# A change to a kernel

A Trainium2 kernel in raw Bass. Each change is traced through the code before it is run; then its result is given, and at the end why.

## The inputs

The reference program's inputs, by name, type and shape:

~~~text
L0_attn_a_x: float32 [8, 256, 512]
L0_attn_a_w_qkv: float32 [512, 768]
L0_attn_a_w_o: float32 [512, 512]
L0_attn_b_wq: float32 [512, 512]
L0_attn_b_wk: float32 [512, 128]
L0_attn_b_wv: float32 [512, 128]
L0_attn_b_wo: float32 [512, 512]
L0_ffn_gate_w: float32 [8, 512]
L0_ffn_base_w: float32 [512, 512]
L0_ffn_base_b: float32 [512]
L0_ffn_lora_A: float32 [8, 16, 512]
L0_ffn_lora_B: float32 [8, 512, 16]
~~~

## The kernel

This version passes the check below. Parts that the changes do not touch are left out, as marked.

~~~python
from contextlib import ExitStack
import concourse.bass as bass
from concourse import mybir
F32 = mybir.dt.float32
F32R = mybir.dt.float32r
U32 = mybir.dt.uint32
ALU = mybir.AluOpType
ACT = mybir.ActivationFunctionType
AX = mybir.AxisListType
P = 128
D = 512
NT = 16
NB = 8
NL = 2
SLOTS = NL * NB
LAST = 2 * SLOTS - 1
RING = 15
XR = 5
EPS = 1e-5
LOWEST = -3e38
SEMS = """axn oxn fxn at ft ah fh al fl nba nbf nga ngf nea nef npa npf nca ncf q0 q1 q2 qe0 qe1 qe2 sw0 sw1 sw2 rc0 rc1 rc2 rs0 rs1
rs2 ra0 ra1 ra2 rh0 rh1 rh2 rl0 rl1 rl2 vt ve st0 st1 st2 st3 sa m mz ml mt mc md0 md1 b ex sel pq pv oe0 oe1 xc
lc rp rd rr mu oh ol om ox fA fe fg fb fC fx xb mx mi mif gx gn w0 w1 te tw wf lw wt wh ll whi wlv wlp vz vinit half out0
out1 out2 out3 xq0 xq1 nmu nhi nlo xl0 xl1 x0_0 x0_1 x1 x2 x3 x4 c_id c_trig c_km c_kr kr c_mask c_bias c_iota wd0 wd1 wd2 wd3 wd4 wd5 wd6 wd7 wl0 wl1 wl2 wl3 wl4 wl5 wl6 wl7 wl8
wl9 wl10 wl11 wl12 wl13 wl14 wl15 wl16"""
class Waits:
    def __init__(self, e):
        self.e, self.passed = e, {}
    def wait_ge(self, sem, value):
        if value > self.passed.get(id(sem), 0):
            self.passed[id(sem)] = value
            self.e.wait_ge(sem, value)
def hybrid_block_kernel(nc, x_in, wqa, woa, wqb, wob, wg, wb, wl, bias_in, trig_in, kmask_in, krow_in, iden_in,
                        mask_in, iota_in, sums, mid, out):
    with ExitStack() as ctx:
        def sb(name, shape, dt):
            return ctx.enter_context(nc.sbuf_tensor(name, shape, dt))
        def pb(name, shape):
            return ctx.enter_context(nc.psum_tensor(name, shape, F32))
        X = sb("X", [P, 2 * XR, D], F32)
        Wst = sb("Wst", [P, 1536], F32)
        WQh = sb("WQh", [P, 4, 768], F32R)
        WQl = sb("WQl", [P, 4, 768], F32R)
        WOh = sb("WOh", [P, 4, D], F32R)
        WOl = sb("WOl", [P, 4, D], F32R)
        WG = sb("WG", [P, 4, 272], F32R)
        WBh = sb("WBh", [P, 4, D], F32R)
        WBl = sb("WBl", [P, 4, D], F32R)
        WLh = sb("WLh", [P, D], F32R)
        WLl = sb("WLl", [P, D], F32R)
        xn = sb("xn", [P, 2, D], F32)
        XH = sb("XH", [P, 4, D], F32R)
        XL = sb("XL", [P, 4, D], F32R)
        Qf = sb("Qf", [P, 6, 256], F32)
        Qs = sb("Qs", [P, 5, 256], F32)
        R = sb("R", [P, 9, 256], F32R)
        Rh = sb("Rh", [P, 4, 256], F32R)
        QK = sb("QK", [P, 4, 1536], F32R)
        V = sb("V", [P, 2, 2, 8, 32], F32)
        PT = sb("PT", [P, RING, 512], F32)
        EF = sb("EF", [P, 2, 2, 2, 128], F32)
        ND = sb("ND", [P, 2, 2, 2, 128], F32)
        Lc = sb("Lc", [P, 128], F32)
        OH = sb("OH", [P, 4, 2, 128], F32R)
        OL = sb("OL", [P, 4, 2, 128], F32R)
# ... lines 66 to 73 left out
        half = sb("half", [P, 2], F32)
        glo = sb("glo", [P, 2, 136], F32)
        mx = sb("mx", [P, 2, 8], F32)
        mi = sb("mi", [P, 2, 8], U32)
        gx = sb("gx", [P, 2], F32)
        gn = sb("gn", [P, 2], F32)
        wsel = sb("wsel", [P, 2, 2], F32)
        mif = sb("mif", [P, 2, 2], F32)
        tw = sb("tw", [P, 2, 2, 8], F32)
        wf = sb("wf", [P, 2, 8], F32)
        LH = sb("LH", [P, 256], F32R)
        LL = sb("LL", [P, 256], F32R)
# ... lines 86 to 88 left out
        iden = sb("iden", [P, 128], F32)
# ... lines 90 to 92 left out
        def queries(p, k):
            return QK[0:k, p % 4, 0:1024].rearrange("r (j q t) -> r j q t", j=4, q=2)
        def keys(p, k):
            return QK[0:k, p % 4, 1024:1536].rearrange("r (a q t) -> r a q t", a=2, q=2)
        SA = [pb(f"SA{i}", [P, 512]) for i in range(2)]
        SB = [pb(f"SB{i}", [P, 512]) for i in range(2)]
        T = [pb(f"T{i}", [P, 512]) for i in range(4)]
        S = {name: ctx.enter_context(nc.semaphore("s_" + name)) for name in SEMS.split()}
        def cols(dram, c, n):
            return dram[c * P:(c + 1) * P, 0:n]
        NL_ = Qs[:, 0:4, :].rearrange("p (o q) (j t) -> p o q j t", o=2, j=2)
# ... lines 104 to 117 left out
        def place(k):
            return k + 5 if 8 <= k < 12 else k - 4 if 12 <= k < 17 else k
        def split_low(e, w, k):
            w.wait_ge(S["whi"], place(k) + 1)
            e.tensor_tensor(wch[k][2], wland[k], wch[k][1].bitcast(F32), ALU.subtract).then_inc(
                S["wlv" if k < 4 else "wlp"], 1)
        def weight(w, k):
            if k < 4:
                w.wait_ge(S["wlv"], k + 1)
            else:
                w.wait_ge(S["wlp"], place(k) - 3)
        def x_free(w, c, n):
            if c == "a" and n // 2 != 1:
                for b in range(3):
                    w.wait_ge(S[f"q{b}"], n // 2)
            elif c == "f":
                for b in range(3):
                    w.wait_ge(S[f"q{b}"], 2)
                w.wait_ge(S["fb"], n - 1)
        def xi(c, n):
            return n % 2 + 2 * int(c == "f" or n // 2 == 1)
        def xt(n):
            return 2 * (n // 2 % XR) + n % 2
        def chunks(b):
            return slice(2 * b, 2 * b + 2) if b < 2 else slice(4, 5)
        def roped(b):
            return R[:, 2 * b:2 * b + 2, :] if b < 2 else R[:, 8:9, :]
        def trigs(i, b):
            return trig[:, i, :].unsqueeze(1).to_broadcast([P, 2 if b < 2 else 1, 256])
        def rope_rc(e, w, s, b):
            w.wait_ge(S["c_trig"], 16)
            w.wait_ge(S[f"qe{b}"], s + 1)
            if b < 2:
                for gg in range(4):
                    w.wait_ge(S[f"st{gg}"], 48 * s)
            else:
                w.wait_ge(S["rl2"], s)
            e.tensor_tensor(roped(b).bitcast(F32), Qf[:, chunks(b), :], trigs(0, b),
                            ALU.mult).then_inc(S[f"rc{b}"], 1)
        def rope_rs(e, w, s, b):
            w.wait_ge(S[f"sw{b}"], 32 * (s + 1))
            e.tensor_tensor(Qs[:, chunks(b), :], Qs[:, chunks(b), :], trigs(1, b), ALU.mult).then_inc(S[f"rs{b}"], 1)
        def rope_ra(e, w, s, b):
            w.wait_ge(S[f"rc{b}"], s + 1)
            w.wait_ge(S[f"rs{b}"], s + 1)
            r = roped(b).bitcast(F32)
            e.tensor_tensor(r, r, Qs[:, chunks(b), :], ALU.add).then_inc(S[f"ra{b}"], 1)
        def rope_rl(e, w, s, b):
            w.wait_ge(S[f"rh{b}"], s + 1)
            if b < 2:
                r = roped(b)
                e.tensor_tensor(r, r.bitcast(F32), Rh[:, chunks(b), :].bitcast(F32), ALU.subtract).then_inc(S[f"rl{b}"], 1)
            else:
                for a in range(2):
                    ins = e.scalar_tensor_tensor(Kl[:, a, :], R[:, 8, :].bitcast(F32), kmask[:, a:a + 1],
                                                 Kh[:, a, :].bitcast(F32), ALU.mult, ALU.subtract)
                ins.then_inc(S["rl2"], 1)
        def normalise(e, w, h):
            w.wait_ge(S["rr"], 32 * (h + 1))
            w.wait_ge(S["xc"], 16 * (h + 1))
            n = ND[:, 0, :, :, :].rearrange("p q j t -> p (q j t)")
            d = ND[:, 1, :, :, :].rearrange("p q j t -> p (q j t)")
            e.tensor_tensor(n, n, d, ALU.mult).then_inc(S["mu"], 1)
        def out_low(e, w, h):
            s, G = divmod(h, 2)
            w.wait_ge(S["oh"], h + 1)
            w.wait_ge(S["om"], 2 * s)
            w.wait_ge(S["ol"], h)
            c = slice(2 * G, 2 * G + 2)
            e.tensor_tensor(OL[:, c, :, :].rearrange("p j q t -> p q j t"), ND[:, 0, :, :, :],
                            OH[:, c, :, :].rearrange("p j q t -> p q j t").bitcast(F32),
                            ALU.subtract).then_inc(S["ol"], 1)
        block = ctx.enter_context(nc.Block())
        @block.sync
        def _(e):
            w = Waits(e)
            def wd(k):
                w.wait_ge(S["wlp"], {17: 13, 18: 13, 19: 14, 20: 15, 21: 16, 22: 17, 23: 17, 24: 18}[k])
                e.dma_start(wland[k], wch[k][0]).then_inc(S[f"wd{k - 17}"], 16)
            def sw(s, b):
                w.wait_ge(S[f"qe{b}"], s + 1)
                w.wait_ge(S[f"ra{b}"], s)
                e.dma_start(Qs[0:P:2, chunks(b), :], Qf[1:P:2, chunks(b), :]).then_inc(S[f"sw{b}"], 16)
                e.dma_start(Qs[1:P:2, chunks(b), :], Qf[0:P:2, chunks(b), :]).then_inc(S[f"sw{b}"], 16)
            def st(p, i):
                s, gg = divmod(p, 4)
                for b in ((0, 1), (2,), (0, 1, 2))[i]:
                    w.wait_ge(S[f"rl{b}" if i else f"rh{b}"], s + 1)
                w.wait_ge(S["b"], 6 * p - 18)
                rows, done = slice(32 * gg, 32 * gg + 32), S[f"st{gg}"]
# ... lines 208 to 216 left out
            def xc(h):
                w.wait_ge(S["oe0"], h + 1)
                w.wait_ge(S["oe1"], h + 1)
                w.wait_ge(S["rd"], 16 * h)
                e.dma_start(Lc[:, :], EF[1:P:8, :, :, :, :].rearrange("p o q j t -> p (o q j t)")).then_inc(S["lc"], 16)
                e.dma_start(ND[1:P:2, 0, :, :, :], EF[0:P:2, 1, :, :, :]).then_inc(S["xc"], 16)
            def xq(h, q):
                w.wait_ge(S[f"oe{q}"], h + 1)
                e.dma_start(NL_[1:P:2, 0, q, :, :], EF[0:P:2, 1, q, :, :]).then_inc(S[f"xq{q}"], 16)
                e.dma_start(NL_[0:P:2, 1, q, :, :], EF[1:P:2, 0, q, :, :]).then_inc(S[f"xq{q}"], 16)
            def rd(h):
                w.wait_ge(S["rp"], h + 1)
                w.wait_ge(S["rr"], 32 * h)
                e.dma_start(sums.rearrange("a (b c) -> (a b) c", c=128), Lc[:, :]).then_inc(S["rd"], 16)
            def rr(h):
                w.wait_ge(S["rd"], 16 * (h + 1))
                w.wait_ge(S["mu"], h)
                for o in range(2):
                    e.dma_start(ND[o:P:2, 1, :, :, :].rearrange("p q j t -> p (q j t)"), sums.rearrange(
                        "r (o x) -> o r x", o=2)[o].unsqueeze(1).to_broadcast([16, 4, 512])).then_inc(S["rr"], 16)
            def store(n):
                w.wait_ge(S["fx"], n + 1)
                w.wait_ge(S[f"out{n % 4}"], 16 * (n // 4))
                t = n % NT
                e.dma_start((out if n >= NT else mid)[t * P:(t + 1) * P, :], X[:, xt(n), :]).then_inc(S[f"out{n % 4}"], 16)
            def xl(s):
                for n in (2 * s - 2 * XR, 2 * s - 2 * XR + 1) + ((2 * s - NT, 2 * s - NT + 1) if s >= NB else ()):
                    w.wait_ge(S[f"out{n % 4}"], 16 * (n // 4 + 1))
                w.wait_ge(S[f"xl{s % 2}"], 16 * ((s - XR) // 2))
                t = s % NB
                e.dma_start(X[:, xt(2 * s):xt(2 * s) + 2, :], (mid if s >= NB else x_in)[256 * t:256 * t + 256, :].rearrange(
                    "(t p) d -> p t d", p=P)).then_inc(S[f"xl{s % 2}"], 16)
            def load(k):
                e.dma_start(wland[k], wch[k][0]).then_inc(S[f"wl{k}"], 16)
            def rows(b):
                e.dma_start(X[:, 2 * b:2 * b + 2, :],
                            x_in[256 * b:256 * b + 256, :].rearrange("(t p) d -> p t d", p=P)).then_inc(S[f"x{b}"], 16)
            for i in range(2):
                e.dma_start(X[:, i, :], x_in[P * i:P * i + P, :]).then_inc(S[f"x0_{i}"], 16)
            e.dma_start(iden[:, :], iden_in).then_inc(S["c_id"], 16)
            load(0); load(1); load(2); load(3)
            e.dma_start(trig[:, :, :].rearrange("p a t -> p (a t)"), trig_in).then_inc(S["c_trig"], 16)
# ... lines 259 to 318 left out
        def _(e):
            w = Waits(e)
            def front(c, n, t, free):
                w.wait_ge(S[c + "xn"], n + 1)
                w.wait_ge(S["c_id"], 16)
                if free[0]:
                    w.wait_ge(S[free[0]], free[1] + 1)
                for k in range(4):
                    ins = e.transpose(t[:, k * P:(k + 1) * P], xn[:, int(c == "f"), k * P:(k + 1) * P], iden[:, :])
                ins.then_inc(S[c + "t"], 1)
            def warm(n, c=256, t=SB[1]):
                w.wait_ge(S["vinit"], 1)
                for i in range(n):
                    e.matmul(t[:, 0:c], V[:, 0, 0, 0:4, :].rearrange("p g d -> p (g d)"),
                             V[:, :, :, :, :].rearrange("p s o g d -> p (s o g d)")[:, 0:c], start=True, stop=True,
                             skip_group_check=True)
            def qkv(s, b, k, t, free=("", 0)):
                weight(w, k if s < NB else 17 + k)
                w.wait_ge(S["al"], 2 * s + 2)
                if free[0]:
                    w.wait_ge(S[free[0]], free[1] + 1)
                for i in range(2):
                    o = t[:, i * 256:(i + 1) * 256]
                    r = slice(2, 4) if s == 1 else slice(0, 2)
                    xh, xl = XH[:, r, k * P:(k + 1) * P], XL[:, r, k * P:(k + 1) * P]
                    c = slice((2 * b + i) * P, (2 * b + i + 1) * P)
                    e.matmul(o, WQh[:, k, c], xh, start=(k == 0 and i == 0), stop=False, skip_group_check=True)
                    e.matmul(o, WQh[:, k, c], xl, start=False, stop=False, skip_group_check=True)
                    ins = e.matmul(o, WQl[:, k, c], xh, start=False, stop=(k == 3), skip_group_check=True)
                if k == 3:
                    ins.then_inc(S[f"q{b}"], 1)
            def vT(s, t, free):
                w.wait_ge(S["qe2"], s + 1)
                if free[0]:
                    w.wait_ge(S[free[0]], free[1] + 1)
                for q in range(2):
                    ins = e.transpose(t[:, q * P:(q + 1) * P], Qf[:, 5, q * P:(q + 1) * P], iden[:, :])
                ins.then_inc(S["vt"], 1)
            def A(p, i):
                s, gg = divmod(p, 4)
# ... lines 359 to 362 left out
                if i >= 2:
                    e.matmul(t[:, :], queries(p, 96)[:, i - 2, 1, :], QK[0:96, gg, 1024:1536], start=True, stop=True,
                             skip_group_check=True).then_inc(S["sa"], 1)
                    return
                for j in range(2):
                    ins = e.matmul(t[:, j * 256:(j + 1) * 256].rearrange("p (a k) -> p a k", a=2),
                                   queries(p, 96)[:, 2 * i + j, 0, :], keys(p, 96)[:, :, 0, :], start=True, stop=True,
                                   skip_group_check=True)
                ins.then_inc(S["sa"], 1)
            def M2(p, t, free):
                w.wait_ge(S["m"], 6 * p + 6)
                w.wait_ge(S["mz"], 1)
                if free[0]:
                    w.wait_ge(S[free[0]], free[1] + 1)
                e.transpose(t[:, 0:128], nm[:, p % 2, :, :].rearrange("p r m -> p (r m)"), iden[:, :]).then_inc(S["mt"], 1)
            def B(u, i):
                p, k = u // 2, 3 * u + i
                w.wait_ge(S[f"md{p % 2}"], 32 * (p // 2 + 1))
                w.wait_ge(S["kr"], 4)
                w.wait_ge(S["ex"], k - 1)
                e.matmul(SB[k % 2][:, :].rearrange("p (j q) -> p j q", j=4), keys(p, 100)[:, u % 2, i // 2, :],
                         queries(p, 100)[:, :, min(i, 1), :], start=True, stop=True,
                         skip_group_check=True).then_inc(S["b"], 1)
            def PV(h, t0, free0, t1, free1):
                s, G = divmod(h, 2)
                w.wait_ge(S["ex"], 12 * h + 12)
                w.wait_ge(S["sel"], 8 * h + 8)
                w.wait_ge(S["ve"], s + 1)
                w.wait_ge(S["vinit"], 1)
                for free in (free0, free1):
                    if free[0]:
                        w.wait_ge(S[free[0]], free[1] + 1)
                for i in range(3):
# ... lines 396 to 399 left out
                    if i == 0:
                        ins.then_inc(S["pq"], 1)
                ins.then_inc(S["pv"], 1)
            def oM(n, k, t, free=("", 0)):
                weight(w, 4 + k if n < NT else 21 + k)
                if n // 2 == SLOTS - 1 and k > 1:
                    w.wait_ge(S["nlo"], n % 2 + 1)
                else:
                    w.wait_ge(S["ol"], 2 * (n // 2) + 1 + k // 2)
                if free[0]:
                    w.wait_ge(S[free[0]], free[1] + 1)
# ... lines 411 to 414 left out
                if k == 3:
                    ins.then_inc(S["om"], 1)
            def fA(n, k, t, free=("", 0)):
                weight(w, 8 + k)
                w.wait_ge(S["fl"], n + 1)
                if free[0]:
                    w.wait_ge(S[free[0]], free[1] + 1)
                e.matmul(t[:, 0:272], XH[:, 2 + n % 2, k * P:(k + 1) * P], WG[:, k, :], start=(k == 0), stop=False,
                         skip_group_check=True)
                ins = e.matmul(t[:, 136:272], XL[:, 2 + n % 2, k * P:(k + 1) * P], WG[:, k, 0:136], start=False,
                               stop=(k == 3), skip_group_check=True)
                if k == 3:
                    ins.then_inc(S["fA"], 1)
            def fB(n, k, t, free=("", 0)):
                weight(w, 12 + k)
                w.wait_ge(S["fl"], n + 1)
                if free[0]:
                    w.wait_ge(S[free[0]], free[1] + 1)
                xh, xl = XH[:, 2 + n % 2, k * P:(k + 1) * P], XL[:, 2 + n % 2, k * P:(k + 1) * P]
                e.matmul(t[:, :], xh, WBh[:, k, :], start=(k == 0), stop=False, skip_group_check=True)
                e.matmul(t[:, :], xh, WBl[:, k, :], start=False, stop=False, skip_group_check=True)
                ins = e.matmul(t[:, :], xl, WBh[:, k, :], start=False, stop=False, skip_group_check=True)
                if k == 3:
                    ins.then_inc(S["fb"], 1)
            def fW(s, t, free):
                w.wait_ge(S["lw"], s + 1)
                if free[0]:
                    w.wait_ge(S[free[0]], free[1] + 1)
                for i in range(2):
                    ins = e.transpose(t[:, i * P:(i + 1) * P], glo[:, i, 0:128], iden[:, :])
                ins.then_inc(S["wt"], 1)
            def fC(n, t):
                weight(w, 16)
                w.wait_ge(S["ll"], n // 2 + 1)
                i = n % 2
                e.matmul(t[:, :], LH[:, i * P:(i + 1) * P], WLh[:, :], start=False, stop=False, skip_group_check=True)
                e.matmul(t[:, :], LH[:, i * P:(i + 1) * P], WLl[:, :], start=False, stop=False, skip_group_check=True)
                e.matmul(t[:, :], LL[:, i * P:(i + 1) * P], WLh[:, :], start=False, stop=True,
                         skip_group_check=True).then_inc(S["fC"], 1)
            warm(5); front("a", 0, T[2], ("", -1)); warm(1); front("a", 1, T[3], ("", -1)); warm(2)
            qkv(0, 2, 0, T[3], ("al", 1)); qkv(0, 2, 1, T[3]); qkv(0, 0, 0, T[0], ("", -1)); qkv(0, 2, 2, T[3])
            qkv(0, 2, 3, T[3]); qkv(0, 0, 1, T[0]); qkv(0, 0, 2, T[0]); vT(0, T[2], ("al", 0)); qkv(0, 0, 3, T[0])
            front("a", 2, T[3], ("qe2", 0)); qkv(0, 1, 0, T[1], ("", -1)); qkv(0, 1, 1, T[1]); qkv(0, 1, 2, T[1])
            qkv(0, 1, 3, T[1]); front("a", 3, T[2], ("ve", 0)); warm(2); qkv(1, 2, 0, T[3], ("al", 2))
            qkv(1, 2, 1, T[3]); qkv(1, 2, 2, T[3]); qkv(1, 2, 3, T[3]); qkv(1, 0, 0, T[0], ("qe0", 0))
            qkv(1, 0, 1, T[0]); qkv(1, 0, 2, T[0]); qkv(1, 0, 3, T[0]); qkv(1, 1, 0, T[1], ("qe1", 0))
            qkv(1, 1, 1, T[1]); warm(1); A(0, 0); A(0, 1); qkv(1, 1, 2, T[1]); A(0, 2); A(0, 3); qkv(1, 1, 3, T[1]); A(0, 4)
            warm(1); A(0, 5); warm(1); A(1, 0); M2(0, T[2], ("al", 3)); warm(1); A(1, 1); warm(1)
            A(1, 2); warm(1); A(1, 3); front("a", 4, T[2], ("ml", 0)); warm(1, 128); A(1, 4)
            warm(1); A(1, 5); warm(1); A(2, 0); M2(1, T[0], ("qe0", 1)); A(2, 1); warm(2); B(0, 0); B(0, 1)
            vT(1, T[2], ("al", 4)); front("a", 5, T[3], ("qe2", 1)); B(0, 2); A(2, 2)
            B(1, 0); A(2, 3); B(1, 1); A(2, 4); B(1, 2); A(2, 5); A(3, 0); M2(2, T[1], ("qe1", 1)); B(2, 0)
            B(2, 1); A(3, 1); B(2, 2); B(3, 0); A(3, 2); A(3, 3); B(3, 1); A(3, 4); B(3, 2)
            qkv(2, 0, 0, T[0], ("ml", 1)); B(4, 0); A(3, 5); B(4, 1); qkv(2, 0, 1, T[0]); qkv(2, 0, 2, T[0])
            B(4, 2); M2(3, T[3], ("al", 5)); B(5, 0); PV(0, T[1], ("ml", 2), T[2], ("ve", 1)); B(5, 1)
            qkv(2, 2, 0, T[3], ("ml", 3)); qkv(2, 2, 1, T[3]); A(4, 0); A(4, 1); qkv(2, 2, 2, T[3]); B(5, 2)
            qkv(2, 2, 3, T[3]); B(6, 0); A(4, 2); B(6, 1); A(4, 3); qkv(2, 0, 3, T[0]); B(6, 2)
            qkv(2, 1, 0, T[1], ("oe0", 0)); A(4, 4); A(4, 5); B(7, 0); B(7, 1); qkv(2, 1, 1, T[1]); A(5, 0)
            B(7, 2); M2(4, T[2], ("oe1", 0)); A(5, 1); qkv(2, 1, 2, T[1]); qkv(2, 1, 3, T[1]); A(5, 2); A(5, 3)
            PV(1, T[0], ("qe0", 2), T[2], ("ml", 4)); A(5, 4); A(5, 5); B(8, 0); A(6, 0); B(8, 1); A(6, 1)
            vT(2, T[2], ("oe1", 1)); B(8, 2); A(6, 2); M2(5, T[0], ("oe0", 1)); B(9, 0); A(6, 3)
            front("a", 6, T[2], ("ve", 2)); A(6, 4); B(9, 1); oM(1, 0, T[0], ("ml", 5)); B(9, 2); A(6, 5)
            A(7, 0); oM(1, 1, T[0]); B(10, 0); M2(6, T[1], ("qe1", 2)); A(7, 1); B(10, 1); B(10, 2)
            oM(0, 0, T[1], ("ml", 6)); B(11, 0); A(7, 2); oM(0, 1, T[1]); A(7, 3); B(11, 1); A(7, 4); B(11, 2)
# ... lines 479 to 600 left out
            B(117, 2); B(118, 0); B(118, 1); A(60, 2); A(60, 3); front("f", 26, T[0], ("ml", 59)); B(118, 2)
            B(119, 0); A(60, 4); front("f", 27, T[3], ("oe0", 28)); A(60, 5); A(61, 0); B(119, 1); B(119, 2)
            fA(26, 0, T[2], ("ox", 27)); fA(26, 1, T[2]); M2(60, T[1], ("oe1", 28)); A(61, 1); fA(26, 2, T[2])
            fA(26, 3, T[2]); fB(26, 0, T[0], ("fl", 26)); A(61, 2); fA(27, 0, T[3], ("fl", 27)); fA(27, 1, T[3])
            fA(27, 2, T[3]); fA(27, 3, T[3]); A(61, 3); PV(29, T[1], ("ml", 60), T[2], ("fg", 26)); A(61, 4)
            A(61, 5); B(120, 0); fB(26, 1, T[0]); B(120, 1); A(62, 0); fB(26, 2, T[0]); B(120, 2); A(62, 1)
            M2(61, T[3], ("fg", 27)); fW(13, T[2], ("oe1", 29)); B(121, 0); A(62, 2); fB(26, 3, T[0]); B(121, 1)
            A(62, 3); B(121, 2); fB(27, 0, T[1], ("oe0", 29)); A(62, 4); fC(26, T[0]); fB(27, 1, T[1]); A(62, 5)
            B(122, 0); B(122, 1); A(63, 0); fB(27, 2, T[1]); B(122, 2); M2(62, T[3], ("ml", 61)); A(63, 1)
            B(123, 0); fB(27, 3, T[1]); fC(27, T[1]); B(123, 1); A(63, 2); oM(28, 0, T[2], ("ll", 13))
            B(123, 2); oM(28, 1, T[2]); A(63, 3); A(63, 4); oM(29, 0, T[0], ("fx", 26)); B(124, 0); A(63, 5)
            B(124, 1); oM(29, 1, T[0]); oM(28, 2, T[2]); oM(28, 3, T[2]); B(124, 2); oM(29, 2, T[0])
            M2(63, T[3], ("ml", 62)); B(125, 0); B(125, 1); PV(30, T[1], ("fx", 27), T[2], ("ox", 28)); oM(29, 3, T[0])
            warm(1, t=SA[0]); B(125, 2); warm(1, t=SA[0]); B(126, 0); warm(2, t=SA[0]); front("f", 28, T[3], ("ml", 63))
            B(126, 1); warm(1, t=SA[0]); B(126, 2); B(127, 0); warm(1, t=SA[0]); B(127, 1)
            B(127, 2); fA(28, 0, T[0], ("ox", 29)); fA(28, 1, T[0]); fA(28, 2, T[0]); fA(28, 3, T[0])
            PV(31, T[1], ("oe0", 30), T[3], ("fl", 28)); front("f", 29, T[0], ("fg", 28))
            fB(28, 0, T[2], ("oe1", 30)); fB(28, 1, T[2]); fB(28, 2, T[2]); fA(29, 0, T[1], ("oe0", 31)); fA(29, 1, T[1])
            fA(29, 2, T[1]); fA(29, 3, T[1]); fB(28, 3, T[2]); oM(30, 0, T[3], ("oe1", 31)); oM(30, 1, T[3])
            oM(30, 2, T[3]); oM(30, 3, T[3]); oM(31, 0, T[1], ("fg", 29)); oM(31, 1, T[1]); oM(31, 2, T[1])
            oM(31, 3, T[1]); fB(29, 0, T[0], ("fl", 29)); front("f", 30, T[3], ("ox", 30)); fW(14, T[1], ("ox", 31))
            fB(29, 1, T[0]); fA(30, 0, T[1], ("ll", 14)); fA(30, 1, T[1]); fA(30, 2, T[1]); fA(30, 3, T[1])
            fB(29, 2, T[0]); front("f", 31, T[3], ("fl", 30)); fB(29, 3, T[0]); fC(28, T[2])
            fA(31, 0, T[3], ("fl", 31)); fA(31, 1, T[3]); fA(31, 2, T[3]); fA(31, 3, T[3]); fC(29, T[0])
            fB(30, 0, T[2], ("fx", 28)); fB(30, 1, T[2]); fB(30, 2, T[2]); fB(30, 3, T[2])
            fB(31, 0, T[0], ("fx", 29)); fB(31, 1, T[0]); fW(15, T[1], ("fg", 30)); fB(31, 2, T[0]); fB(31, 3, T[0])
            fC(30, T[2]); fC(31, T[0])
        @block.scalar
        def _(e):
            w = Waits(e)
            def copy(dst, src):
                return e.activation(dst, src, ACT.Copy)
            def high(c, n, t):
                w.wait_ge(S[c + "t"], n + 1)
                x_free(w, c, n)
                copy(XH[:, xi(c, n), :], t[:, :]).then_inc(S[c + "h"], 1)
            def wh(k):
                if k < 17:
                    w.wait_ge(S[f"wl{k}"], 16)
                else:
                    w.wait_ge(S[f"wd{k - 17}"], 16)
                if 17 <= k < 21:
                    for b in range(3):
                        w.wait_ge(S[f"q{b}"], 8)
                if 21 <= k:
                    w.wait_ge(S["om"], 16)
                copy(wch[k][1], wland[k]).then_inc(S["whi"], 1)
            def qe(s, b, t):
                w.wait_ge(S[f"q{b}"], s + 1)
                w.wait_ge(S[f"sw{b}"], 32 * s)
                w.wait_ge(S[f"rc{b}"], s)
                if b == 2:
                    w.wait_ge(S["vt"], s)
                copy(Qf[:, 2 * b:2 * b + 2, :].rearrange("p c t -> p (c t)"), t[:, :]).then_inc(S[f"qe{b}"], 1)
            def ve(s, t):
                w.wait_ge(S["vt"], s + 1)
                w.wait_ge(S["pv"], 2 * s - 2)
                w.wait_ge(S["vinit"], 1)
                copy(V[:, s % 2, :, :, 0:32:2],
                     t[:, 0:256].rearrange("p (q g d) -> p q g d", q=2, d=16)).then_inc(S["ve"], 1)
            def rh(s, b):
                w.wait_ge(S[f"ra{b}"], s + 1)
                for gg in range(4):
                    w.wait_ge(S[f"st{gg}"], 48 * s)
                if b < 2:
                    copy(Rh[:, 2 * b:2 * b + 2, :], R[:, 2 * b:2 * b + 2, :].bitcast(F32)).then_inc(S[f"rh{b}"], 1)
                else:
                    w.wait_ge(S["c_km"], 16)
                    for a in range(2):
                        ins = e.activation(Kh[:, a, :], R[:, 8, :].bitcast(F32), ACT.Identity, scale=kmask[:, a:a + 1])
                    ins.then_inc(S["rh2"], 1)
            def mc(p, t):
                w.wait_ge(S["mt"], p + 1)
                w.wait_ge(S[f"md{p % 2}"], 32 * (p // 2))
                copy(mT[:, p % 2, 0, :], t[0:16, 0:128]).then_inc(S["mc"], 1)
            def mr(p):
                w.wait_ge(S["mc"], p + 1)
                w.wait_ge(S["b"], 6 * p - 18)
                e.dma_start(QK[96:98, p % 4, 0:1024].bitcast(F32),
                            mT[:, p % 2, 0, :].bitcast(F32)).then_inc(S[f"md{p % 2}"], 16)
                w.wait_ge(S["ml"], p + 1)
                e.dma_start(QK[98:100, p % 4, 0:1024].bitcast(F32),
                            mT[:, p % 2, 1, :].bitcast(F32)).then_inc(S[f"md{p % 2}"], 16)
            def ex(u, i):
                k = 3 * u + i
                w.wait_ge(S["b"], k + 1)
                if k >= RING:
                    w.wait_ge(S["pv"], (k - RING) // 12 + 1)
                elif k < 6:
                    w.wait_ge(S["wlv"], 4)
                else:
                    w.wait_ge(S["wlp"], k - 5)
                e.activation(PT[:, k % RING, :], SB[k % 2][:, :], ACT.Exp, scale=0.25).then_inc(S["ex"], 1)
            def oe(h, q, t):
                w.wait_ge(S["pv" if q else "pq"], h + 1)
                w.wait_ge(S["xc"], 16 * h)
                w.wait_ge(S["lc"], 16 * h)
                w.wait_ge(S["kr"], 4)
                if h == LAST:
                    for b in range(3):
                        w.wait_ge(S[f"ra{b}"], SLOTS)
                else:
                    w.wait_ge(S["ol"], h)
                src = t[:, :].rearrange("p (j o t) -> p o j t", j=2, o=2)
                copy(EF[:, :, q, :, :], src)
                if h == LAST:
                    copy(NL_[:, :, q, :, :], src).then_inc(S[f"oe{q}"], 1)
                else:
                    copy(ND[:, 0, q, :, :], src[:, 0, :, :]).then_inc(S[f"oe{q}"], 1)
            def oh(h):
                s, G = divmod(h, 2)
                w.wait_ge(S["mu"], h + 1)
                w.wait_ge(S["om"], 2 * s)
                copy(OH[:, 2 * G:2 * G + 2, :, :].rearrange("p j q t -> p q j t"),
                     ND[:, 0, :, :, :]).then_inc(S["oh"], 1)
            def hq(h, q):
                s, G = divmod(h, 2)
                w.wait_ge(S["nmu"], q + 1)
                w.wait_ge(S["om"], 2 * s)
                copy(OH[:, 2 * G:2 * G + 2, q, :], NL_[:, 0, q, :, :]).then_inc(S["nhi"], 1)
            def norm(c, n):
                f, i, t = int(c == "f"), n % 2, xt(n)
                w.wait_ge(S["np" + c], n + 1)
                w.wait_ge(S[c + "t"], n)
                e.activation(nb[:, f, i:i + 1], nme[:, f, i:i + 1], ACT.Identity,
                             scale=rs[:, f, i:i + 1]).then_inc(S["nc" + c], 1)
                w.wait_ge(S["nc" + c], n + 1)
                e.activation(xn[:, f, :], X[:, t, :], ACT.Identity, bias=nb[:, f, i:i + 1],
                             scale=rs[:, f, i:i + 1]).then_inc(S[c + "xn"], 1)
            def krows():
                w.wait_ge(S["c_kr"], 16)
                for n in range(4):
                    copy(QK[96:100, n, 1024:1536],
                         ND[96:100, 0, :, :, :].rearrange("r q j t -> r (q j t)")).then_inc(S["kr"], 1)
            def fe(n, t):
                w.wait_ge(S["fA"], n + 1)
                w.wait_ge(S["wt"], n // 2)
                copy(glo[:, n % 2, :], t[:, 0:136]).then_inc(S["fe"], 1)
            def gate_exp(s):
                w.wait_ge(S["mi"], 2 * s + 2)
                w.wait_ge(S["tw"], s)
                for i in range(2):
                    e.activation(gx[:, i:i + 1], mx[:, i, 0:1], ACT.Exp, bias=mx[:, i, 1:2], scale=-1.0).then_inc(
                        S["gx"], 1)
                copy(mif[:, :, :], mi[:, :, 0:2]).then_inc(S["mif"], 1)
                w.wait_ge(S["gx"], 2 * s + 2)
                e.activation(gn[:, :], gx[:, :], ACT.Copy, bias=0.5, scale=0.5).then_inc(S["gn"], 1)
            def gw(s):
                w.wait_ge(S["w0"], s + 1)
                for i in range(2):
                    ins = e.activation(wsel[:, i, 1:2], gx[:, i:i + 1], ACT.Identity, scale=wsel[:, i, 0:1])
                ins.then_inc(S["w1"], 1)
            def lora_high(s, t):
                w.wait_ge(S["wt"], s + 1)
                w.wait_ge(S["fC"], 2 * s)
                copy(LH[:, :], t[:, 0:256]).then_inc(S["wh"], 1)
            norm("a", 0); wh(0); norm("a", 1); high("a", 0, T[2]); high("a", 1, T[3]); wh(1); wh(2); wh(3)
            qe(0, 2, T[3]); wh(4); norm("a", 2); ve(0, T[2]); qe(0, 0, T[0]); high("a", 2, T[3]); norm("a", 3)
            rh(0, 2); qe(0, 1, T[1]); high("a", 3, T[2]); wh(5); rh(0, 0); wh(6); wh(7); rh(0, 1); qe(1, 2, T[3]); wh(12)
            wh(13); wh(14); qe(1, 0, T[0]); wh(15); wh(16); norm("a", 4); krows(); qe(1, 1, T[1]); mc(0, T[2])
            mr(0); high("a", 4, T[2]); norm("a", 5); mc(1, T[0]); ex(0, 0); mr(1); ex(0, 1); ve(1, T[2]); ex(0, 2)
            rh(1, 2); ex(1, 0); wh(8); wh(9); wh(10); wh(11)
            ex(1, 1); ex(1, 2)
            rh(1, 0); high("a", 5, T[3]); mc(2, T[1]); ex(2, 0); ex(2, 1); mr(2); ex(2, 2); ex(3, 0); rh(1, 1)
            ex(3, 1); ex(3, 2); norm("a", 6); ex(4, 0); ex(4, 1); ex(4, 2); mc(3, T[3]); mr(3); oe(0, 0, T[1])
            oe(0, 1, T[2]); ex(5, 0); ex(5, 1); ex(5, 2); qe(2, 2, T[3]); ex(6, 0); ex(6, 1); qe(2, 0, T[0])
            ex(6, 2); ex(7, 0); ex(7, 1); ex(7, 2); mc(4, T[2]); qe(2, 1, T[1]); mr(4); oh(0); oe(1, 1, T[2])
            ex(8, 0); oe(1, 0, T[0]); ex(8, 1); ve(2, T[2]); mc(5, T[0]); ex(8, 2); ex(9, 0); mr(5); rh(2, 2)
            ex(9, 1); ex(9, 2); rh(2, 0); ex(10, 0); mc(6, T[1]); ex(10, 1); high("a", 6, T[2]); mr(6)
            ex(10, 2); ex(11, 0); norm("a", 7); ex(11, 1); oh(1); ex(11, 2); high("a", 7, T[3]); ex(12, 0)
            ex(12, 1); rh(2, 1); ex(12, 2); mc(7, T[3]); mr(7); norm("a", 8); oe(2, 0, T[1]); oe(2, 1, T[2])
            ex(13, 0); ex(13, 1); norm("f", 0); ex(13, 2); qe(3, 2, T[3]); ex(14, 0); ex(14, 1); norm("f", 1)
            high("f", 0, T[1]); ex(14, 2); ex(15, 0); high("f", 1, T[3]); ex(15, 1); mc(8, T[2]); ex(15, 2)
            fe(0, T[1]); mr(8); qe(3, 0, T[0]); fe(1, T[1]); oh(2); gate_exp(0); oe(3, 1, T[2]); gw(0)
            ex(16, 0); oe(3, 0, T[0]); ex(16, 1); ex(16, 2); rh(3, 2); ve(3, T[2]); mc(9, T[0]); ex(17, 0)
            ex(17, 1); mr(9); ex(17, 2); qe(3, 1, T[1]); lora_high(0, T[2]); rh(3, 0); ex(18, 0); mc(10, T[1])
            ex(18, 1); ex(18, 2); mr(10); high("a", 8, T[2]); ex(19, 0); norm("a", 9); oh(3); ex(19, 1)
            ex(19, 2); rh(3, 1); ex(20, 0); high("a", 9, T[3]); ex(20, 1); ex(20, 2); mc(11, T[3]); mr(11)
            oe(4, 0, T[1]); oe(4, 1, T[2]); ex(21, 0); ex(21, 1); norm("a", 10); ex(21, 2); norm("f", 2)
            qe(4, 2, T[3]); ex(22, 0); ex(22, 1); norm("f", 3); high("f", 2, T[1]); ex(22, 2); ex(23, 0)
# ... lines 781 to 855 left out
        def _(e):
            w = Waits(e)
            def split_low_v(k):
                split_low(e, w, k)
            def low(c, n, t):
                w.wait_ge(S[c + "h"], n + 1)
                x_free(w, c, n)
                e.tensor_tensor(XL[:, xi(c, n), :], t[:, :], XH[:, xi(c, n), :].bitcast(F32),
                                ALU.subtract).then_inc(S[c + "l"], 1)
            def stats(c, n):
                f, i, t = int(c == "f"), n % 2, xt(n)
# ... lines 867 to 873 left out
                else:
                    w.wait_ge(S[f"xl{s % 2}"], 16 * ((s - XR) // 2 + 1))
                e.bn_stats(st6[:, f, i, :], X[:, t, :]).then_inc(S["nb" + c], 1)
                w.wait_ge(S["nb" + c], n + 1)
# ... lines 878 to 883 left out
            def Am(p, i):
                k = 6 * p + i
                w.wait_ge(S["sa"], k + 1)
                w.wait_ge(S["mz"], 1)
                if i == 0:
# ... lines 889 to 891 left out
                for j in range(512 // n):
                    a, h, q = (j % 2, 2 * i + j // 2, 0) if i < 2 else (j, i - 2, 1)
                    x = SA[k % 2][:, j * n:(j + 1) * n]
                    ins = e.tensor_tensor_reduce(x, x, mask[:, 256 - n:256], 1.0, LOWEST, ALU.add, ALU.max,
                                                 nm[:, p % 2, 0, 8 * a + 2 * h + q:8 * a + 2 * h + q + 1])
                ins.then_inc(S["m"], 1)
            def ml(p, t):
                w.wait_ge(S["mc"], p + 1)
                e.tensor_tensor(mT[:, p % 2, 1, :], t[0:16, 0:128], mT[:, p % 2, 0, :].bitcast(F32),
                                ALU.subtract).then_inc(S["ml"], 1)
            def rc(s, b):
                rope_rc(e, w, s, b)
            def rs_(s, b):
                rope_rs(e, w, s, b)
            def ra(s, b):
                rope_ra(e, w, s, b)
            def rl(s, b):
                rope_rl(e, w, s, b)
            def rp(h):
                w.wait_ge(S["lc"], 16 * (h + 1))
                e.reciprocal(Lc[:, :], Lc[:, :]).then_inc(S["rp"], 1)
            def rq(h, q):
                w.wait_ge(S[f"xq{q}"], 32)
                e.reciprocal(NL_[:, 1, q, :, :], NL_[:, 1, q, :, :]).then_inc(S["rp"], 1)
            def mq(h, q):
                w.wait_ge(S["rp"], h + 1 + q)
                e.tensor_tensor(NL_[:, 0, q, :, :], NL_[:, 0, q, :, :], NL_[:, 1, q, :, :], ALU.mult).then_inc(S["nmu"], 1)
            def lq(h, q):
                G = h % 2
                w.wait_ge(S["nhi"], q + 1)
                e.tensor_tensor(OL[:, 2 * G:2 * G + 2, q, :], NL_[:, 0, q, :, :],
                                OH[:, 2 * G:2 * G + 2, q, :].bitcast(F32), ALU.subtract).then_inc(S["nlo"], 1)
            def mu(h):
                normalise(e, w, h)
            def ol(h):
                out_low(e, w, h)
            def ox(n, t):
                w.wait_ge(S["om"], n + 1)
                e.tensor_tensor(X[:, xt(n), :], t[:, :], X[:, xt(n), :], ALU.add).then_inc(S["ox"], 1)
            def fE(n, t):
                w.wait_ge(S["fe"], n + 1)
                e.tensor_tensor(glo[:, n % 2, :], t[:, 136:272], glo[:, n % 2, :], ALU.add).then_inc(S["fg"], 1)
            def fG(s):
                w.wait_ge(S["fg"], 2 * s + 2)
                w.wait_ge(S["w1"], s)
                for i in range(2):
                    e.max(mx[:, i, :], glo[:, i, 128:136]).then_inc(S["mx"], 1)
                for i in range(2):
                    w.wait_ge(S["mx"], 2 * s + i + 1)
                    e.max_index(mi[:, i, :], mx[:, i, :], glo[:, i, 128:136]).then_inc(S["mi"], 1)
            def gr(s):
                w.wait_ge(S["gn"], s + 1)
                e.reciprocal(wsel[:, :, 0], gn[:, :]).then_inc(S["w0"], 1)
                w.wait_ge(S["c_iota"], 16)
                w.wait_ge(S["mif"], s + 1)
                w.wait_ge(S["wf"], s)
                e.tensor_tensor(tw.rearrange("p i k x -> p (i k) x"), iota[:, :].unsqueeze(1).to_broadcast([P, 4, 8]),
                                mif.rearrange("p i k -> p (i k)").unsqueeze(2).to_broadcast([P, 4, 8]),
                                ALU.is_equal).then_inc(S["te"], 1)
            def lora_low(s, t):
                w.wait_ge(S["wh"], s + 1)
                w.wait_ge(S["fC"], 2 * s)
                e.tensor_tensor(LL[:, :], t[:, 0:256], LH[:, :].bitcast(F32), ALU.subtract).then_inc(S["ll"], 1)
            def fx(n, t):
                w.wait_ge(S["fC"], n + 1)
                w.wait_ge(S["xb"], n + 1)
                e.tensor_tensor(X[:, xt(n), :], t[:, :], X[:, xt(n), :], ALU.add).then_inc(S["fx"], 1)
            stats("a", 0); stats("a", 1); split_low_v(0); low("a", 0, T[2]); low("a", 1, T[3]); split_low_v(1)
            split_low_v(2); split_low_v(3); stats("a", 2); stats("a", 3); rc(0, 2); rc(0, 0); rs_(0, 2); ra(0, 2)
            low("a", 2, T[3]); rs_(0, 0); rl(0, 2); low("a", 3, T[2]); ra(0, 0); rc(0, 1); rs_(0, 1); ra(0, 1); rl(0, 0)
            rl(0, 1); stats("a", 4); stats("a", 5); Am(0, 0); Am(0, 1); Am(0, 2); Am(0, 3); Am(0, 4); Am(0, 5)
            Am(1, 0); Am(1, 1); ml(0, T[2]); Am(1, 2); Am(1, 3); Am(1, 4); Am(1, 5); low("a", 4, T[2]); Am(2, 0)
            ml(1, T[0]); Am(2, 1)
            Am(2, 2); Am(2, 3); rl(1, 2); Am(2, 4)
            Am(2, 5); ml(2, T[1]); Am(3, 0); stats("a", 6); Am(3, 1); stats("a", 7); Am(3, 2); low("a", 5, T[3]); Am(3, 3)
            Am(3, 4); Am(3, 5); stats("a", 8); ml(3, T[3]); Am(4, 0); Am(4, 1); rp(0); Am(4, 2); Am(4, 3)
            Am(4, 4); Am(4, 5); Am(5, 0); Am(5, 1); ml(4, T[2]); Am(5, 2); Am(5, 3); Am(5, 4); Am(5, 5)
            Am(6, 0); Am(6, 1); Am(6, 2); ml(5, T[0]); Am(6, 3); Am(6, 4); rp(1); Am(6, 5); rl(2, 2)
            ml(6, T[1]); Am(7, 0); Am(7, 1); Am(7, 2); low("a", 6, T[2]); Am(7, 3); Am(7, 4); stats("a", 9)
            Am(7, 5); low("a", 7, T[3]); ox(0, T[1]); stats("f", 0); ml(7, T[3]); ox(1, T[0]); stats("f", 1)
            Am(8, 0); Am(8, 1); rp(2); Am(8, 2); Am(8, 3); Am(8, 4); low("f", 0, T[1]); Am(8, 5); Am(9, 0)
            low("f", 1, T[3]); ml(8, T[2]); Am(9, 1); fE(0, T[1]); Am(9, 2); Am(9, 3); Am(9, 4); fE(1, T[1])
            fG(0); gr(0); Am(9, 5); Am(10, 0); Am(10, 1); Am(10, 2); ml(9, T[0]); rp(3); Am(10, 3); rl(3, 2)
            Am(10, 4); lora_low(0, T[2]); Am(10, 5); fx(0, T[3]); ml(10, T[1]); Am(11, 0); Am(11, 1)
            low("a", 8, T[2]); fx(1, T[0]); Am(11, 2); Am(11, 3); Am(11, 4); Am(11, 5); low("a", 9, T[3])
            ox(2, T[1]); stats("f", 2); ml(11, T[3]); stats("a", 10); stats("a", 11); ox(3, T[0]); stats("f", 3)
            Am(12, 0); Am(12, 1); rp(4); Am(12, 2); Am(12, 3); Am(12, 4); Am(12, 5); low("f", 2, T[1])
# ... lines 979 to 1025 left out
        def _(e):
            w = Waits(e)
            def power(c, n, m=1):
                f, i = int(c == "f"), n % 2
                w.wait_ge(S["ne" + c], n + m)
                w.wait_ge(S[c + "xn"], n + m - 2)
                e.tensor_tensor(rs[:, f, i:i + m], ve_[:, f, i:i + m], half[:, 0:m], ALU.pow).then_inc(S["np" + c], m)
            def addbias(n):
                w.wait_ge(S["c_bias"], 16)
                w.wait_ge(S["fxn"], n + 1)
                t = xt(n)
                e.tensor_tensor(X[:, t, :], X[:, t, :], bias[:, :], ALU.add).then_inc(S["xb"], 1)
            def causal(u, i):
                k = 3 * u + i
                blk = PT[:, k % RING, :].rearrange("p (j q) -> p j q", j=4)
                w.wait_ge(S["ex"], k + 1)
                e.affine_select(out=blk, in_=blk, compare_op=ALU.is_ge, fill=0.0, base=0,
                                pattern=[[0, 4], [1, 128]], channel_multiplier=-1).then_inc(S["sel"], 1)
            def rc(s, b):
                rope_rc(e, w, s, b)
            def rs_(s, b):
                rope_rs(e, w, s, b)
            def ra(s, b):
                rope_ra(e, w, s, b)
            def rl(s, b):
                rope_rl(e, w, s, b)
            def mu(h):
                normalise(e, w, h)
            def ol(h):
                out_low(e, w, h)
            def gt(s):
                w.wait_ge(S["te"], s + 1)
                w.wait_ge(S["w1"], s + 1)
                t4 = tw.rearrange("p i k x -> p (i k) x")
                e.tensor_tensor(t4, t4, wsel.rearrange("p i k -> p (i k)").unsqueeze(2).to_broadcast([P, 4, 8]),
                                ALU.mult).then_inc(S["tw"], 1)
            def fH(s):
                w.wait_ge(S["tw"], s + 1)
                w.wait_ge(S["wt"], s)
                e.tensor_tensor(wf[:, :, :], tw[:, :, 0, :], tw[:, :, 1, :], ALU.add).then_inc(S["wf"], 1)
                w.wait_ge(S["wf"], s + 1)
                lo = glo[:, :, 0:128].rearrange("p i (a r) -> p i a r", r=16)
                e.tensor_tensor(lo, lo, wf[:, :, :].unsqueeze(3).to_broadcast([P, 2, 8, 16]),
                                ALU.mult).then_inc(S["lw"], 1)
            def clear():
                e.memset(nm[:, :, :, :], 0.0).then_inc(S["mz"], 1)
                e.memset(V[:, :, :, :, :], 1.0).then_inc(S["vinit"], 1)
            def split_low_p(k):
                w.wait_ge(S["wlv"], 4)
                if k > 4:
                    for b in range(3):
                        w.wait_ge(S[f"rl{b}"], 1)
                split_low(e, w, k)
            e.memset(half[:, :], -0.5).then_inc(S["half"], 1)
            w.wait_ge(S["half"], 1)
            clear()
            power("a", 0); power("a", 1); power("a", 2); split_low_p(4); power("a", 3); split_low_p(5); split_low_p(6)
# ... lines 1083 to 1150 left out
_IN = ["x", "wqa", "woa", "wqb", "wob", "wg", "wb", "wl", "bias", "trig", "kmask", "krow", "iden", "mask", "iota"]
def kernel(L0_attn_a_x, L0_attn_a_w_qkv, L0_attn_a_w_o, L0_attn_b_wq, L0_attn_b_wk, L0_attn_b_wv,
# ... lines 1153 to 1156 left out
    def lay(w):
        w = np.asarray(w)
        q = w[:, 0:512].reshape(512, 4, 2, 4, 8, 2).transpose(0, 3, 1, 2, 4, 5).reshape(512, 512)
        return np.ascontiguousarray(np.concatenate([q, w[:, 512:768]], axis=1))
    def lay_o(w):
        w = np.asarray(w).reshape(2, 4, 2, 2, 16, 512).transpose(0, 2, 1, 4, 3, 5)
        return np.ascontiguousarray(w.reshape(512, 512))
# ... lines 1164 to 1192 left out
    args = [nc.dram_tensor("in_" + n, arrays[n].shape, mybir.dt.from_np(arrays[n].dtype),
                           kind="ExternalInput").ap() for n in _IN]
    out = nc.dram_tensor("out_0", (2048, 512), F32, kind="ExternalOutput").ap()
    sums = nc.dram_tensor("sums", (16, 1024), F32, kind="Internal").ap()
    mid = nc.dram_tensor("mid", (2048, 512), F32, kind="Internal").ap()
# ... lines 1198 to 1201 left out
~~~

## The check

Each version is built for the chip and then run in the instruction-level simulator with its race detector on. The run must end, and the outputs must be finite and agree with the reference within bounds. A version can fail by a data race, a semaphore race, a deadlock, NaN or inf, wrong values, a read of memory that it has not written, or a refusal by the build. The simulator fills memory that was never written with NaN and refuses most reads of bytes that still belong to an earlier tile.

## Change 1, to the kernel above

~~~diff
--- before.py
+++ after.py
@@ -451,6 +451,42 @@
                 e.matmul(t[:, :], LH[:, i * P:(i + 1) * P], WLl[:, :], start=False, stop=False, skip_group_check=True)
                 e.matmul(t[:, :], LL[:, i * P:(i + 1) * P], WLh[:, :], start=False, stop=True,
                          skip_group_check=True).then_inc(S["fC"], 1)
+            def upper_lower(x, y, swap, stat, mov, start, stop):
+                r0, r1 = slice(0, 64), slice(64, 128)
+                a, b = (y, x) if swap else (x, y)
+                sa, sb_ = (stat[1], stat[0]) if swap else stat
+                e.matmul(a[:, :], sa[r0, :], mov[r0, :], start=start, stop=stop, skip_group_check=True)
+                return e.matmul(b[:, :], sb_[r1, :], mov[r1, :], start=start, stop=stop, skip_group_check=True)
+            def last_fB(swap, x, y):
+                w.wait_ge(S["fl"], 32)
+                for k in range(4):
+                    weight(w, 12 + k)
+                    xh = [XH[:, 2 + i, k * P:(k + 1) * P] for i in range(2)]
+                    xl = [XL[:, 2 + i, k * P:(k + 1) * P] for i in range(2)]
+                    upper_lower(x, y, swap, xh, WBh[:, k, :], k == 0 and not swap, False)
+                    upper_lower(x, y, swap, xh, WBl[:, k, :], False, False)
+                    upper_lower(x, y, swap, xl, WBh[:, k, :], False, False)
+            def last_fW(t, u):
+                w.wait_ge(S["lw"], 16)
+                for i in range(2):
+                    e.transpose(t[:, i * 64:(i + 1) * 64], glo[0:64, i, 0:128], iden[0:64, 0:64])
+                    ins = e.transpose(u[:, i * 64:(i + 1) * 64], glo[64:128, i, 0:128], iden[64:128, 64:128])
+                ins.then_inc(S["wt"], 1)
+            def apart(t, u):
+                e.matmul(t[:, :], WLh[0:64, 0:128], WLl[0:64, :], start=True, stop=True, skip_group_check=True)
+                e.matmul(u[:, :], WLh[64:128, 0:128], WLl[64:128, :], start=True, stop=True, skip_group_check=True)
+            def last_fC(x, y, t, u):
+                weight(w, 16)
+                w.wait_ge(S["ll"], 16)
+                lh = [LH[:, i * P:(i + 1) * P] for i in range(2)]
+                ll = [LL[:, i * P:(i + 1) * P] for i in range(2)]
+                for swap in (True, False):
+                    upper_lower(x, y, swap, lh, WLh[:, :], False, False)
+                    upper_lower(x, y, swap, lh, WLl[:, :], False, False)
+                    ins = upper_lower(x, y, swap, ll, WLh[:, :], False, not swap)
+                    if swap:
+                        apart(t, u)
+                ins.then_inc(S["fC"], 2)
             warm(5); front("a", 0, T[2], ("", -1)); warm(1); front("a", 1, T[3], ("", -1)); warm(2)
             qkv(0, 2, 0, T[3], ("al", 1)); qkv(0, 2, 1, T[3]); qkv(0, 0, 0, T[0], ("", -1)); qkv(0, 2, 2, T[3])
             qkv(0, 2, 3, T[3]); qkv(0, 0, 1, T[0]); qkv(0, 0, 2, T[0]); vT(0, T[2], ("al", 0)); qkv(0, 0, 3, T[0])
@@ -622,9 +658,10 @@
             fB(29, 1, T[0]); fA(30, 0, T[1], ("ll", 14)); fA(30, 1, T[1]); fA(30, 2, T[1]); fA(30, 3, T[1])
             fB(29, 2, T[0]); front("f", 31, T[3], ("fl", 30)); fB(29, 3, T[0]); fC(28, T[2])
             fA(31, 0, T[3], ("fl", 31)); fA(31, 1, T[3]); fA(31, 2, T[3]); fA(31, 3, T[3]); fC(29, T[0])
-            fB(30, 0, T[2], ("fx", 28)); fB(30, 1, T[2]); fB(30, 2, T[2]); fB(30, 3, T[2])
-            fB(31, 0, T[0], ("fx", 29)); fB(31, 1, T[0]); fW(15, T[1], ("fg", 30)); fB(31, 2, T[0]); fB(31, 3, T[0])
-            fC(30, T[2]); fC(31, T[0])
+            w.wait_ge(S["fx"], 30)
+            w.wait_ge(S["fg"], 32)
+            last_fB(False, T[2], T[0]); last_fW(T[1], T[3]); last_fB(True, T[2], T[0])
+            last_fC(T[2], T[0], T[1], T[3])
         @block.scalar
         def _(e):
             w = Waits(e)
@@ -753,7 +790,13 @@
             def lora_high(s, t):
                 w.wait_ge(S["wt"], s + 1)
                 w.wait_ge(S["fC"], 2 * s)
-                copy(LH[:, :], t[:, 0:256]).then_inc(S["wh"], 1)
+                if s == SLOTS - 1:
+                    for r in range(2):
+                        ins = copy(LH.rearrange("r (i h t) -> r i h t", i=2, h=2)[:, :, r, :],
+                                   (T[1], T[3])[r][:, 0:128].rearrange("r (i t) -> r i t", i=2))
+                    ins.then_inc(S["wh"], 1)
+                else:
+                    copy(LH[:, :], t[:, 0:256]).then_inc(S["wh"], 1)
             norm("a", 0); wh(0); norm("a", 1); high("a", 0, T[2]); high("a", 1, T[3]); wh(1); wh(2); wh(3)
             qe(0, 2, T[3]); wh(4); norm("a", 2); ve(0, T[2]); qe(0, 0, T[0]); high("a", 2, T[3]); norm("a", 3)
             rh(0, 2); qe(0, 1, T[1]); high("a", 3, T[2]); wh(5); rh(0, 0); wh(6); wh(7); rh(0, 1); qe(1, 2, T[3]); wh(12)
@@ -951,7 +994,15 @@
             def lora_low(s, t):
                 w.wait_ge(S["wh"], s + 1)
                 w.wait_ge(S["fC"], 2 * s)
-                e.tensor_tensor(LL[:, :], t[:, 0:256], LH[:, :].bitcast(F32), ALU.subtract).then_inc(S["ll"], 1)
+                if s == SLOTS - 1:
+                    for r in range(2):
+                        ins = e.tensor_tensor(LL.rearrange("r (i h t) -> r i h t", i=2, h=2)[:, :, r, :],
+                                              (T[1], T[3])[r][:, 0:128].rearrange("r (i t) -> r i t", i=2),
+                                              LH.rearrange("r (i h t) -> r i h t", i=2, h=2)[:, :, r, :].bitcast(F32),
+                                              ALU.subtract)
+                    ins.then_inc(S["ll"], 1)
+                else:
+                    e.tensor_tensor(LL[:, :], t[:, 0:256], LH[:, :].bitcast(F32), ALU.subtract).then_inc(S["ll"], 1)
             def fx(n, t):
                 w.wait_ge(S["fC"], n + 1)
                 w.wait_ge(S["xb"], n + 1)
~~~

### Trace

1. Hunks, in order.
- Tensor queue, new helpers: `upper_lower` (K=64 matmuls, rows 0:64 into bank a, rows 64:128 into bank b), `last_fB`, `last_fW` (64-row transposes, increments `wt`), `apart` (dummy matmuls), `last_fC` (increments `fC` by 2).
- Tensor schedule: the old `fB`/`fW`/`fC` calls for 30, 31 and slot 15 go. In come waits `fx`>=30 and `fg`>=32 and the new calls on T[2], T[0], T[1], T[3].
- Scalar: `lora_high(15)` copies T[1] and T[3] into LH in two pieces.
- Vector: `lora_low(15)` does the same into LL.

2. Which token tile lands in which bank? `last_fB(False, T[2], T[0])` has x=T[2], y=T[0], `xh[0]`=XH[:,2] (n=30), `xh[1]`=XH[:,3] (n=31). Without swap: a=x with stat[0], rows 0:64; b=y with stat[1], rows 64:128. With swap: a=y with stat[1], rows 0:64; b=x with stat[0], rows 64:128. So T[2] gets both halves of n=30 and T[0] both halves of n=31. Each of xh*WBh, xh*WBl, xl*WBh appears for every k and half, matching the removed terms. The readers `fx(30)` and `fx(31)` are called in left-out lines; the removed `fC(30, T[2]); fC(31, T[0])` fixes those banks.

3. Start flags. `k == 0 and not swap` is True only on the first pair, once for T[2] and once for T[0]. Each clears its own 2 KiB bank over all four quadrants (M=128). Every later matmul there has start False: swap pass, and all of `last_fC`. No partial sum is reset, and all 512 columns are set by the first write.

4. Bank release. Before T[2] and T[0] are overwritten, `fx(28)` and `fx(29)` must have read them; `w.wait_ge(S["fx"], 30)` covers both. T[1] last held fA(30) and T[3] fA(31). Each is read first by `fe`, then by `fE`, which waits on `fe` and increments `fg`; `fg`>=32 covers both banks.

5. Does moving these waits earlier make a cycle? `fx(29)` needs fC=30, from `fC(29, T[0])`, issued before. `fg`=32 needs `fE(31)`, hence `fe(31)`, hence fA(31), also issued before; `fe(31)` waits `wt`>=15, given by fW(14). The vector tail order is left out, but in the old code fW(15) came after a wait on fx 30 and itself needs `lw` 16, which follows `fG(15)` and fg 32. So neither increment can sit behind `lora_low(15)`. Nothing printed that precedes them needs fB(30) or later. No cycle.

6. Removed increments: `fb` no longer reaches 31 and 32. The printed waiter is `x_free`: `w.wait_ge(S["fb"], n - 1)`, whose largest trip, n=31, asks 30. fB(29,3) supplies 30. Satisfied. `stats` is partly left out and is not guessed at.

7. `fC`: 30 after `fC(29)`, then 32 in one step. `fx(30)` asks 31, `fx(31)` asks 32, `lora_high(15)` and `lora_low(15)` ask 30. All are met; n=30 merely starts later. A step other than 1 also occurs in `power`, through `then_inc(..., m)`. The increment rides the last T[0] matmul; is T[2]'s complete then? The Trainium skill's TensorE page states that matmuls in different row tiles still complete in program order, so one increment on the last suffices. The same argument covers `wt` on the second T[3] transpose.

8. Two row tiles in one bank at once? The Trainium skill's PSUM page says different row tiles must not write one bank together, and software must keep them apart. Within a pass the top tile writes one bank and the bottom tile the other. The mapping flips twice.
First flip: the last two matmuls of pass False are T[2] (top) and T[0] (bottom). Next come transposes T[1] top, T[3] bottom, T[1] top, T[3] bottom, then T[0] top and T[2] bottom. Starts are in order, so T[0] top starts after the second T[3] bottom transpose has started. That transpose uses the same rows as the earlier T[0] bottom matmul. So that stream has left its rows.
Second flip: `last_fC` starts with swap True, the same mapping as the end of `last_fB(True)`, so no flip there. After it `apart` puts T[1] top and T[3] bottom, 512 columns each, before T[2] top and T[0] bottom. T[2] top must follow T[1] top's stream on its own rows, by which time T[2] bottom has finished streaming and has had 512 columns to drain. The first flip has the shorter gap; its drain is closed by in-order completion and two transposes rather than by a semaphore.

9. Does `apart` destroy T[1] or T[3] while they are needed? It comes after `w.wait_ge(S["ll"], 16)`. `ll`=16 is on the second subtraction of `lora_low(15)`, which waits `wh`=16, on the second copy of `lora_high(15)`. Scalar and vector are strict FIFO, and those are the last readers. Its operands WLh and WLl were already in use before fC(28).

10. Transposes: input `glo[0:64, i, 0:128]`, output [128, 64], identity 64x64. `iden[64:128, 64:128]` is a diagonal block, and both operands start at partition 64, a legal row position. T[1][:, 0:128] holds tokens 0:64 of i=0 then i=1; T[3] holds tokens 64:128. LH viewed (i h t) with h=2, t=64: element i*128 + r*64 + t, so r=0 comes from T[1], r=1 from T[3]. All 256 columns are written, for LH and LL alike. `last_fW` waits `lw`>=16 before reading glo.

11. LH/LL reuse: both writers wait `fC`>=30, the end of fC(28) and fC(29). `last_fC` reads after `ll`>=16, which follows `wh`. LH slices [64,128] against WLh [64,512] give [128,512], one bank.

12. Forecast: steps 2 to 11 yield no fault. The riskiest new access is the T[0]/T[2] row-tile exchange after `last_fB(False)`. It is closed by the four transposes of `last_fW` between the passes; the second exchange is closed by `apart(t, u)`. The remaining doubt is how strictly row-tile bank sharing is checked, and after it the builder's view of the 64-row operands. A pass is expected.

Verdict before the run: it passes the check (chance of passing: 80 in 100).

### Result

The version failed with a data race.

~~~text
PsumBankConflict: PSUM bank conflict (core 0): PE WRITE(T0) and the earlier PE WRITE(T0) both use PSUM bank 4, partitions 0-31, and nothing orders them: the earlier instruction is PE instruction #3955 and engine PE is only synchronized with PE instructions through #3931. PSUM collision: two Tensor Engine matmuls from different row tiles (stationary operands at SBUF partitions 64 and 0, tiling mode 64x128) write the same PSUM bank quadrant (partitions 0-127 and 0-127) without ordering. The PE array runs different row tiles of one tiling mode concurrently; on trn2 this is NRT error 1004 (PSUM_COLLISION) at 4 or more fp32 columns per matmul and silently wrong sums at 1-2 columns.
Prior Instruction I-6395 :  PE Matmult out=[dt.float32@T0_set:[[512, 128], [1, 512]]] in=[dt.float32r@WBh_set+132608:[[2048, 64], [1, 512]], dt.float32r@XL_set+132992:[[2048, 64], [1, 128]]] start_tensor_calc=False stop_tensor_calc=False tile_size=(64, 128) tile_position=(64, 0) 
Current Instruction I-6401 :  PE Matmult out=[dt.float32@T0_set:[[512, 128], [1, 512]]] in=[dt.float32r@WBh_set:[[2048, 64], [1, 512]], dt.float32r@XH_set+1536:[[2048, 64], [1, 128]]] start_tensor_calc=False stop_tensor_calc=False tile_size=(64, 128) tile_position=(0, 0) 
~~~

## Trying a fix

Both instructions write T[0]. The earlier, #3955, is the xl*WBh matmul of `last_fB(False, ...)` at k=3 on rows 64:128; the current one is the first of `last_fB(True, ...)` on rows 0:64. A pass holds 4*3*2=24 matmuls, and 3955-3931=24: the tensor queue is synchronized only up to the pass's start. Step 8 took issue order and intervening transposes for ordering. The change's `swap` sets this off. A completed increment must be waited for by the tensor queue, or an explicit drain placed there, before each flip. `wt` reaches 16 on `last_fW`'s last transpose, after the whole pass, so waiting there suffices. `last_fC` has the same slip: its `ll` wait reaches back only to `last_fW`, and `apart` orders nothing. A seventeenth `wt` increment covers that flip; an early `fC` increment would release `fx(30)`.

~~~diff
--- before.py
+++ after.py
@@ -486,5 +486,7 @@
                     ins = upper_lower(x, y, swap, ll, WLh[:, :], False, not swap)
                     if swap:
+                        ins.then_inc(S["wt"], 1)
                         apart(t, u)
+                        w.wait_ge(S["wt"], 17)
                 ins.then_inc(S["fC"], 2)
             warm(5); front("a", 0, T[2], ("", -1)); warm(1); front("a", 1, T[3], ("", -1)); warm(2)
@@ -661,5 +663,7 @@
             w.wait_ge(S["fx"], 30)
             w.wait_ge(S["fg"], 32)
-            last_fB(False, T[2], T[0]); last_fW(T[1], T[3]); last_fB(True, T[2], T[0])
+            last_fB(False, T[2], T[0]); last_fW(T[1], T[3])
+            w.wait_ge(S["wt"], 16)
+            last_fB(True, T[2], T[0])
             last_fC(T[2], T[0], T[1], T[3])
         @block.scalar
~~~

Each wait follows the issue of its own increment, so neither can deadlock, and in-order completion covers the earlier matmuls on both banks. Printed waits on `wt` elsewhere ask at most 16; the seventeenth increment comes after the sixteenth has been waited for, so it cannot race with them. The remaining risks are a left-out use of `wt` and a later fault in the 64-row products that the first message hid. A pass is likely. Chance of passing: 88 in 100.

The patched version passed the check.

The run confirms that the two completion waits give the check its order at both exchanges; neither wait was tested alone, and the patched version was not run on a chip. The patch cures the fault and keeps the change. `wt`>=16 orders slightly more than needed: it also waits for the transposes into T[1] and T[3].

## Why change 1 failed

The Trainium skill's PSUM page gives the rule: different row tiles must not write one bank quadrant at the same time, and it is software that must order those writes. Before the change the `fB` and `fC` matmuls into these banks used all 128 rows, so queue order was enough. On a chip, overlapping writes of 512 columns would give error 1004; whether they overlap behind four transposes was not run, so harm there is unclear.

The trace in hindsight. Step 8 found the place and the rule, then closed it wrongly: "closed by in-order completion and two transposes rather than by a semaphore". Completing in order does not mean that the earlier write ends before the later one begins. The drain was argued, not shown, and the change has no wait on the pass's own completion between the passes. That was visible before the run.

Step 8's second closure, `apart`, has the same gap: matmuls to other banks are not a wait. The patched version keeps `apart` and adds `w.wait_ge(S["wt"], 17)` after it.

Step 7's single increment on the last matmul holds: the patched version leaves it so and passes. Step 12 named the right riskiest access but let intervening work close it.

To carry over. When a change lets a PSUM bank quadrant pass from one row tile to another of the same tiling mode, look for a completion wait or an explicit drain that covers the earlier tile's last matmul before the other tile's first write. Transposes or dummy matmuls to other banks in between do not supply that ordering to the checker.
